# A change to a kernel

A Trainium2 kernel in Tile for eight cores. Each change is traced through the code before it is run; then its result is given, and at the end why.

## The inputs

From the reference program:

~~~python
kernel_name = 'mk_xattn_ffn_d1_seqx_r8_da9ce2'
~~~

The reference program's inputs, by name, type and shape, before any split over the cores:

~~~text
x: bfloat16 [16, 64, 128]
ctx_1024: bfloat16 [16, 64, 128]
L0_xattn_igate_kernel: bfloat16 [384, 8]
L0_xattn_igate_bias: bfloat16 [8]
L0_xattn_fgate_kernel: bfloat16 [384, 8]
L0_xattn_fgate_bias: bfloat16 [8]
L0_xattn_outnorm_weight: bfloat16 [8, 16]
L0_ffn_g1: bfloat16 [128]
L0_ffn_be1: bfloat16 [128]
L0_ffn_mix_w: bfloat16 [128, 128]
L0_ffn_mix_b: bfloat16 [128]
L0_ffn_g2: bfloat16 [128]
L0_ffn_be2: bfloat16 [128]
L0_ffn_router_w: bfloat16 [128, 8]
L0_ffn_w1: bfloat16 [8, 128, 512]
L0_ffn_b1: bfloat16 [8, 512]
L0_ffn_w2: bfloat16 [8, 512, 128]
L0_ffn_b2: bfloat16 [8, 128]
~~~

## The kernel

This version passes the check below.

~~~python
import numpy as np
from concourse import mybir
from concourse.libnrt import PhysicalAddress, get_dma_mask_from_physical, logical_to_physical_core_id
F32 = mybir.dt.float32
F16 = mybir.dt.float16
BF = mybir.dt.bfloat16
A = mybir.AluOpType
ACT = mybir.ActivationFunctionType
ENG = mybir.EngineType
X = mybir.AxisListType.X
EPS = 1e-5
def input_shard_spec():
    c = ("core_a", "core_b", "hbm")
    return {"x": (c, None, None), "ctx_1024": (c, None, None)}
def _const32():
    ident = np.eye(128, dtype=np.float32)
    eps = np.tile([[EPS * EPS / (1.0 + EPS), EPS]], (128, 1))
    j = np.concatenate([ident - 1.0 / 128, np.full((128, 1), 1.0 / 128)], 1)
    return np.concatenate([eps, j], 1).astype(np.float32)
def _const16():
    k = np.arange(128)
    same_b = k[:, None] // 64 == k[None] // 64
    lsel = -((k[:, None, None] % 64 == np.arange(8)[None, :, None]) & same_b[:, None, :]).astype(np.float16)
    return lsel.reshape(128, -1)
def kernel(tc, ins, outs):
    nc = tc.nc
    out = outs[0]
    ins = {k: a[tuple([slice(None)] * len(a.shape))] for k, a in ins.items()}
    v, s, g, t = nc.vector, nc.scalar, nc.gpsimd, nc.tensor
    NB, S, E = 2, 64, 128
    H, DH = 8, 16
    NE, FF = 8, 512
    P = "L0_ffn_"
    n32j = nc.inline_tensor(_const32(), name="pack32j")
    n16 = nc.inline_tensor(_const16(), name="pack16")
    B2 = [slice(0, 64), slice(64, 128)]
    with (
        tc.sbuf_pool(name="const", bufs=1) as cp,
        tc.sbuf_pool(name="work", bufs=1) as wp,
        tc.sbuf_pool(name="hbuf", bufs=1) as hp,
        tc.psum_pool(name="banks", bufs=1) as qp,
    ):
        def ct(name, shape, dt=F32):
            return cp.tile(shape, dt, name=name)
        def wt(name, shape, dt=F32):
            return wp.tile(shape, dt, name=name)
        psum = qp.tile([128, 8, 512], F32, name="psum")
        def ps(bank, shape):
            if len(shape) == 2:
                return psum[:, bank, 0:shape[1]]
            return psum[:, bank, 0:shape[1] * shape[2]].rearrange("p (a b) -> p a b", a=shape[1])
        xs = wt("xs", [128, E], BF)
        cx = wt("cx", [128, E], BF)
        wg = ct("wg", [128, 2, 3, H], BF)
        bg = ct("bg", [128, 2, H], BF)
        tri_t = ct("tri", [128, 128])
        id_t = ct("id32", [128, 128])
        tri, id32 = tri_t[:], id_t[:]
        k32j = ct("k32j", [128, 131])
        epsA, epsB, jm = k32j[:, 0:1], k32j[:, 1:2], k32j[:, 2:131]
        k16 = ct("k16", [128, 1024], F16)
        lsel = k16[:].rearrange("p (h t) -> p h t", h=H)
        msk = ct("msk", [128, S], BF)
        onw = ct("onw", [128, H, DH], BF)
        mixw = ct("mixw", [128, E], BF)
        cols = ct("cols", [128, 3], BF)
        be2c = ct("be2c", [128, 1], BF)
        w1 = ct("w1", [128, NE, FF], BF)
        w2 = ct("w2", [128, NE, 4, E], BF)
        b1r = ct("b1r", [128, FF], BF)
        kmb = ct("kmb", [128, H], BF)
        b1z = ct("b1z", [128, FF], BF)
        rw = ct("rw", [128, NE], BF)
        b2r = ct("b2r", [128, E], BF)
        idb = ct("idb", [128, 128], BF)
        jnk = ct("jnk", [128, 8])
        neg = ct("neg", [128, S])
        every = wt("every", [128, 8, E], BF)
        cmh = ct("cmh", [128, 128], F16)
        mh = ct("mh", [128, 1])
        vb = wt("vb", [128, NB, H, 34], BF)
        jb = ct("jb", [128, 128], BF)
        idh = ct("idh", [128, 128], F16)
        fi = wt("fi", [128, 2, 64])
        sp = wt("sp", [128, 64])
        x3x = wt("x3x", [128, E + 1])
        x3c = x3x[:, 0:E]
        g2r = ct("g2r", [128, E], BF)
        dbe = ct("dbe", [128, 128], BF)
        one = ct("one", [128, 128], BF)
        with tc.manual_schedule(engines={ENG.PE, ENG.Activation, ENG.DVE, ENG.Pool, ENG.SP}):
            v.memset(b1z[:], 0.0)
            v.memset(idb[:], 0.0)
            v.memset(b1r[:], 0.0)
            v.memset(b2r[:], 0.0)
            v.memset(cmh[:], 0.0)
            nc.sync.dma_start(out=xs[:], in_=ins["x"].rearrange("b s e -> (b s) e"))
            s.dma_start(out=cx[:], in_=ins["ctx_1024"].rearrange("b s e -> (b s) e"))
            nc.sync.dma_start(out=wg[:, 0], in_=ins["L0_xattn_fgate_kernel"].rearrange("(c p) h -> p c h", p=128))
            nc.sync.dma_start(out=bg[:, 0], in_=ins["L0_xattn_fgate_bias"].partition_broadcast(128))
            nc.sync.dma_start(out=wg[:, 1], in_=ins["L0_xattn_igate_kernel"].rearrange("(c p) h -> p c h", p=128))
            nc.sync.dma_start(out=k16[:], in_=n16[:, :])
            nc.sync.dma_start(out=bg[:, 1], in_=ins["L0_xattn_igate_bias"].partition_broadcast(128))
            nc.sync.dma_start(out=onw[:], in_=ins["L0_xattn_outnorm_weight"].partition_broadcast(128))
            nc.sync.dma_start(out=k32j[:], in_=n32j[:, :])
            nc.sync.dma_start(out=mixw[:], in_=ins[P + "mix_w"])
            for j, k in enumerate(["g1", "be1", "mix_b"]):
                nc.sync.dma_start(out=cols[:, j:j + 1], in_=ins[P + k].unsqueeze(1))
            nc.sync.dma_start(out=be2c[:], in_=ins[P + "be2"].unsqueeze(1))
            nc.sync.dma_start(out=g2r[:], in_=ins[P + "g2"].partition_broadcast(128))
            nc.sync.dma_start(out=b1r[0:NE], in_=ins[P + "b1"])
            nc.sync.dma_start(out=rw[:], in_=ins[P + "router_w"])
            for q_ in range(2):
                es = slice(4 * q_, 4 * q_ + 4)
                nc.sync.dma_start(out=w1[:, es], in_=ins[P + "w1"][es].rearrange("e d f -> d e f"))
                nc.sync.dma_start(out=w2[:, es], in_=ins[P + "w2"][es].rearrange("e (p c) d -> p e c d", c=4))
            nc.sync.dma_start(out=b2r[0:NE], in_=ins[P + "b2"])
            wz = b1z[:]
            def warm(tile, n, w=128):
                for _ in range(n):
                    t.matmul(tile[:, 0:w], lhsT=wz[:, 0:128], rhs=wz[:, 0:w], start=True, stop=True, skip_group_check=True)
            wp0 = ps(4, [128, 512])
            warm(wp0, 4, 512)
            g.affine_select(out=idb[:], in_=idb[:], compare_op=A.not_equal, fill=1.0, base=0,
                            pattern=[[-1, 128]], channel_multiplier=1)
            v.memset(kmb[:], 0.25)
            v.memset(id32, 0.0)
            v.memset(tri, 1.0)
            v.memset(msk[:], 0.0)
            g.affine_select(out=kmb[:], in_=kmb[:], compare_op=A.is_ge, fill=0.0, base=0,
                            pattern=[[-DH, H]], channel_multiplier=1)
            g.affine_select(out=kmb[:], in_=kmb[:], compare_op=A.is_ge, fill=0.0, base=DH - 1,
                            pattern=[[DH, H]], channel_multiplier=-1)
            for b in range(NB):
                g.affine_select(out=msk[B2[b]], in_=msk[B2[b]], compare_op=A.is_ge, fill=-30000.0, base=0,
                                pattern=[[1, S]], channel_multiplier=-1)
            g.affine_select(out=tri, in_=tri, compare_op=A.is_ge, fill=0.0, base=0,
                            pattern=[[1, 128]], channel_multiplier=-1)
            g.affine_select(out=id32, in_=id32, compare_op=A.not_equal, fill=1.0, base=0,
                            pattern=[[-1, 128]], channel_multiplier=1)
            v.memset(jnk[:], 1.0)
            s.activation(out=jnk[:, 0:1], in_=jnk[:, 7:8], func=ACT.Softplus)
            v.memset(mh[:], -0.5)
            v.memset(vb[:], 0.0)
            v.memset(fi[:], 0.0)
            v.memset(sp[:], 0.0)
            v.memset(neg[:], -3.0e38)
            v.memset(one[:], 1.0)
            v.memset(x3x[:, E:E + 1], (E * EPS) ** 0.5)
            for b in range(NB):
                v.memset(vb[B2[b], b, :, 32:33], 1.0)
                v.memset(vb[B2[b], b, :, 33:34], -1.0)
            g.memset(every[:], 0.0)
            def stats(src, nm):
                st = wt(nm + "_st", [128, 6])
                mv = wt(nm + "_mv", [128, 2])
                v.bn_stats(out=st[:], in_=src)
                v.bn_aggr(out=mv[:], in_=st[:])
                return mv
            px = ps(0, [128, 128])
            t.matmul(px, lhsT=xs[:], rhs=idb[:], start=True, stop=True)
            xT = wt("xT", [128, 128], BF)
            s.copy(xT[:], px[:])
            mv0 = stats(xs[:], "x0")
            v.memset(tri_t[0:64, 64:128], 0.0)
            ve0 = wt("ve0", [128, 1])
            v.tensor_scalar(out=ve0[:], in0=mv0[:, 1:2], scalar1=EPS, scalar2=None, op0=A.add)
            rs0 = wt("rs0", [128, 1])
            g.tensor_tensor(out=rs0[:], in0=ve0[:], in1=mh[:], op=A.pow)
            v.tensor_scalar(out=jb[:], in0=idb[:], scalar1=-1.0 / 128, scalar2=None, op0=A.add)
            warm(wp0, 3)
            pk = ps(1, [128, 128])
            t.matmul(pk, lhsT=cx[:], rhs=idb[:], start=True, stop=True)
            kT = wt("kT", [128, 128], BF)
            s.copy(kT[:], pk[:])
            c3 = cx[:].rearrange("p (h d) -> p h d", h=H)
            vs = wt("vs", [128, H])
            cg = wt("cg", [128, 2, H])
            wc = ct("wc", [128, 2, H], F16)
            q = wt("q", [128, E], F16)
            def values(b):
                v.scalar_tensor_tensor(out=vb[B2[b], b, :, 0:16], scalar=-1.0 / DH, op0=A.mult, op1=A.add,
                                       in0=vs[B2[b]].unsqueeze(2).to_broadcast([64, H, DH]), in1=c3[B2[b]])
            NA = 4
            halves = ((0, NA), (NA, H - NA))
            pas = [ps(5, [128, NA, S]), ps(6, [128, H - NA, S])]
            def mask(k):
                t.matmul(pas[k][:], lhsT=idb[:], rhs=msk[:].unsqueeze(1).to_broadcast([128, halves[k][1], S]), start=True,
                         stop=False, skip_group_check=True)
            pws = [ps(2, [128, H]), ps(3, [128, H])]
            pcgs = {}
            def gate_w(k):
                t.matmul(pws[k][:], lhsT=jb[:], rhs=wg[:, k, 0], start=True, stop=True)
                v.tensor_copy(wc[:, k], pws[k][:])
            def gate_c(k):
                p = pcgs[k] = ps(7, [128, H])
                t.matmul(p[:], lhsT=kT[:], rhs=wg[:, k, 1], start=True, stop=False)
                t.matmul(p[:], lhsT=kT[:], rhs=wg[:, k, 2], start=False, stop=True)
            def gate_x(k):
                p = ps((2, 3)[k], [128, H])
                t.matmul(p[:], lhsT=xT[:], rhs=wc[:, k], start=True, stop=True)
                v.scalar_tensor_tensor(out=fi[:, k, 0:H], in0=p[:], scalar=rs0[:], in1=cg[:, k], op0=A.mult, op1=A.add)
            warm(wp0, 1)
            gate_w(0)
            mask(0)
            gate_c(0)
            v.tensor_reduce(out=vs[:], in_=c3, axis=X, op=A.add)
            v.tensor_tensor(out=cg[:, 0], in0=pcgs[0][:], in1=bg[:, 0], op=A.add)
            warm(wp0, 1, 64)
            gate_x(0)
            s.activation(out=sp[:, 0:H], in_=fi[:, 0, 0:H], func=ACT.Softplus, scale=-1.0)
            s.preload_act_table_set("natural_log_exp_and_others")
            mask(1)
            gate_w(1)
            gate_c(1)
            v.tensor_copy(cg[:, 1], pcgs[1][:])
            values(0)
            warm(wp0, 3)
            gate_x(1)
            warm(wp0, 1)
            v.tensor_scalar(out=q[:], in0=xs[:], scalar1=mv0[:, 0:1], scalar2=rs0[:], op0=A.subtract, op1=A.mult)
            values(1)
            psc = ps(7, [128, H, S])
            pga = ps(0, [128, S])
            for b in range(NB):
                t.matmul(pga[B2[b]], lhsT=sp[:], rhs=tri[:, B2[b]], start=True, stop=False)
            for b in range(NB):
                t.matmul(pga[B2[b]], lhsT=fi[:, 1], rhs=id32[:, B2[b]], start=False, stop=True)
            m1 = wt("m1", [128, S], BF)
            v.tensor_tensor_scan(out=m1[:], data0=pga[:], data1=neg[:], initial=-3.0e38, op0=A.max, op1=A.max)
            pat = ps(2, [128, H])
            t.matmul(pat[:], lhsT=tri, rhs=sp[:, 0:H], start=True, stop=True)
            pq = ps(1, [128, 128])
            t.matmul(pq[:], lhsT=q[:], rhs=idb[:], start=True, stop=True)
            qT = wt("qT", [128, 128], F16)
            s.copy(qT[:], pq[:])
            ncs = wt("ncs", [128, H])
            v.tensor_copy(ncs[:], pat[:])
            at = wt("at", [128, H])
            v.tensor_tensor(out=at[:], in0=ncs[:], in1=fi[:, 1, 0:H], op=A.add)
            ahl = wt("ahl", [128, 2, H - NA], BF)
            v.tensor_copy(ahl[:, 0], at[:, NA:H])
            v.tensor_tensor(out=ahl[:, 1], in0=at[:, NA:H], in1=ahl[:, 0], op=A.subtract)
            v.tensor_tensor(out=ncs[:], in0=ncs[:], in1=bg[:, 1], op=A.subtract)
            for pa, (h0, n) in zip(pas, halves):
                for h in range(n):
                    t.matmul(pa[:, h], lhsT=lsel[:, h0 + h], rhs=m1[:], start=False, stop=True, skip_group_check=True)
            kblk = wt("kblk", [128, H, 128], BF)
            g.tensor_tensor(out=kblk[:], in0=kT[:].unsqueeze(1).to_broadcast([128, H, 128]),
                            in1=kmb[:].unsqueeze(2).to_broadcast([128, H, 128]), op=A.mult)
            for b in range(NB):
                g.tensor_tensor(out=vb[B2[b], b, :, 16:32], in0=vb[B2[b], b, :, 0:16], in1=onw[B2[b]], op=A.mult)
            for h in range(H):
                for b in range(NB):
                    t.matmul(psc[B2[b], h], lhsT=kblk[:, h, B2[b]], rhs=qT[:, B2[b]], start=True, stop=True, skip_group_check=True)
            for k in range(2):
                t.matmul(pas[1][:], lhsT=idb[:], rhs=ahl[:, k].unsqueeze(2).to_broadcast([128, H - NA, S]),
                         start=False, stop=True, skip_group_check=True)
            pn = ps(3, [128, H])
            for b in range(NB):
                t.matmul(pn[B2[b]], lhsT=m1[:], rhs=lsel[:, :, 64 * b], start=True, stop=True, skip_group_check=True)
            ncm = wt("ncm", [128, H])
            v.tensor_tensor(out=ncm[:], in0=pn[:], in1=ncs[:], op=A.add)
            ex = wt("ex", [128, H, S])
            cT = wt("cT", [128, H, S], F16)
            en = wt("en", [128, H])
            for h in range(NA):
                s.activation(out=ex[:, h], in_=pas[0][:, h], func=ACT.Exp, bias=at[:, h:h + 1])
            s.activation(out=ex[:, NA:H], in_=pas[1][:], func=ACT.Exp)
            s.activation(out=en[:], in_=ncm[:], func=ACT.Exp)
            for hs in (slice(0, 2), slice(2, NA), slice(NA, H)):
                v.tensor_tensor(out=cT[:, hs], in0=psc[:, hs], in1=ex[:, hs], op=A.mult)
            enp = wt("enp", [128, H])
            v.tensor_scalar(out=enp[:], in0=en[:], scalar1=1e-6, scalar2=None, op0=A.add)
            wp1 = ps(0, [128, 512])
            warm(wp1, 6)
            phA = ps(4, [128, H, DH])
            phB = ps(2, [128, H, 18])
            for hr in (range(0, NA), range(NA, H)):
                for o, c in ((phA, slice(0, 16)), (phB, slice(16, 34))):
                    for h in hr:
                        for b in range(NB):
                            t.matmul(o[B2[b], h], lhsT=cT[:, h], rhs=vb[:, b, h, c], start=True, stop=True, skip_group_check=True)
                if hr[0] == 0:
                    warm(wp1, 4)
            t1 = ct("t1", [128, E])
            g.tensor_tensor(out=t1[:], in0=id32, in1=mixw[:], op=A.add)
            g1s = ct("g1s", [128, 1])
            g.tensor_scalar(out=g1s[:], in0=cols[:, 0:1], scalar1=float((1.0 + EPS) ** -0.5), scalar2=None, op0=A.mult)
            jg = ct("jg", [128, E + 1])
            g.tensor_scalar(out=jg[:, 0:E], in0=jm[:, 0:E], scalar1=g1s[:], scalar2=None, op0=A.mult)
            g.tensor_copy(jg[:, E:E + 1], cols[:, 1:2])
            c32 = ct("c32", [128, 1])
            g.tensor_copy(c32[:], cols[:, 2:3])
            g.tensor_tensor(out=dbe[:], in0=idb[:], in1=be2c[:].to_broadcast([128, 128]), op=A.mult)
            pA1 = ps(0, [128, E + 1])
            t.matmul(pA1[:], lhsT=t1[:], rhs=jg[:], start=True, stop=True)
            px2 = ps(4, [128, 128])
            p1s = {}
            PB = (5, 6, 7, 0, 1, 2, 3, 4)
            def pbank(e, bank):
                p1s[e] = ps(bank, [128, 512])
            pbank(0, 5)
            warm(p1s[0], 4)
            sq = wt("sq", [128, H, DH])
            s.activation(out=sq[:], in_=phA[:], func=ACT.Square, scale=0.25)
            t.matmul(px2[:], lhsT=xs[:], rhs=idb[:], start=True, stop=False)
            nx = wt("nx", [128, H])
            v.tensor_reduce(out=nx[:], in_=phB[:, :, 16:18], axis=X, op=A.max)
            n1 = wt("n1", [128, H])
            v.scalar_tensor_tensor(out=n1[:], in0=nx[:], scalar=1e-6, in1=enp[:], op0=A.add, op1=A.max)
            a1t = ct("a1t", [128, E])
            s.copy(a1t[:], pA1[:, 0:E])
            ssq = wt("ssq", [128, H])
            v.tensor_reduce(out=ssq[:], in_=sq[:], axis=X, op=A.add)
            n2 = wt("n2", [128, H])
            v.scalar_tensor_tensor(out=n2[:], in0=n1[:], scalar=1e-6, in1=n1[:], op0=A.mult, op1=A.mult)
            den = wt("den", [128, H])
            v.tensor_tensor(out=den[:], in0=n2[:], in1=ssq[:], op=A.add)
            ldh = wt("ldh", [128, H])
            s.activation(out=ldh[:], in_=den[:], func=ACT.Ln)
            rh = wt("rh", [128, H])
            s.activation(out=rh[:], in_=ldh[:], func=ACT.Exp, scale=-0.5)
            rc = ct("rc", [128, 1])
            v.tensor_scalar(out=rc[:], in0=pA1[:, E:E + 1], scalar1=c32[:, 0:1], scalar2=None, op0=A.add)
            pgj = ps(1, [128, 2, E + 1])
            t.matmul(pgj[:, 0], lhsT=a1t[:], rhs=jm, start=True, stop=True)
            t.matmul(pgj[:, 1], lhsT=rc[:].to_broadcast([128, 128]), rhs=jm, start=True, stop=True)
            warm(p1s[0], 2)
            gj = ct("gj", [128, E + 1], F16)
            s.copy(gj[:], pgj[:, 0])
            crow = ct("crow", [128, E + 1])
            s.copy(crow[:], pgj[:, 1])
            ya = wt("ya", [128, H, DH], F16)
            v.tensor_tensor(out=ya[:], in0=phB[:, :, 0:16], in1=rh[:].unsqueeze(2).to_broadcast([128, H, DH]), op=A.mult)
            x2 = wt("x2", [128, E], F16)
            v.tensor_tensor(out=x2[:], in0=ya[:].rearrange("p h d -> p (h d)"), in1=xs[:], op=A.add)
            def bias1(e, cs=(0, 1, 2, 3)):
                for c in cs:
                    t.matmul(p1s[e][:, 128 * c:128 * c + 128], lhsT=b1r[:, c::4], rhs=idb[:, e:e + 1].to_broadcast([128, 128]),
                             start=(c == cs[0]), stop=False, skip_group_check=True)
            t.matmul(px2[:], lhsT=ya[:].rearrange("p h d -> p (h d)"), rhs=idb[:], start=False, stop=True)
            warm(p1s[0], 4)
            x2T = wt("x2T", [128, 128], F16)
            s.copy(x2T[:], px2[:])
            mv2 = stats(x2[:], "x2")
            pp = ps(3, [128, E + 1])
            t.matmul(pp[:], lhsT=x2T[:], rhs=gj[:], start=True, stop=True)
            for e in range(5):
                if e:
                    pbank(e, PB[e])
                bias1(e)
            pbank(5, PB[5])
            pbank(6, PB[6])
            pbank(7, PB[7])
            bias1(7, (2, 3))
            ldz = wt("ldz", [128, 1])
            s.activation(out=ldz[:], in_=mv2[:, 1:2], func=ACT.Ln, bias=epsB)
            rsz = wt("rsz", [128, 1])
            s.activation(out=rsz[:], in_=ldz[:], func=ACT.Exp, scale=-0.5)
            ld2 = wt("ld2", [128, 1])
            s.activation(out=ld2[:], in_=mv2[:, 1:2], func=ACT.Ln, bias=epsA)
            rs2 = wt("rs2", [128, 1])
            s.activation(out=rs2[:], in_=ld2[:], func=ACT.Exp, scale=-0.5)
            x2c = wt("x2c", [128, E], F16)
            v.tensor_scalar(out=x2c[:], in0=x2[:], scalar1=mv2[:, 0:1], scalar2=None, op0=A.subtract)
            zc = wt("zc", [128, E])
            v.scalar_tensor_tensor(out=zc[:], in0=x2c[:], scalar=rsz[:], in1=crow[:, 0:E], op0=A.mult, op1=A.add)
            v.scalar_tensor_tensor(out=x3c[:, 0:E], in0=pp[:, 0:E], scalar=rs2[:], in1=zc[:], op0=A.mult, op1=A.add)
            xsq = wt("xsq", [128, E + 1])
            ss3 = wt("ss3", [128, 1])
            v.scalar_tensor_tensor(out=xsq[:], in0=x3x[:], scalar=1.0, in1=x3x[:], op0=A.mult, op1=A.mult, accum_out=ss3[:])
            ld3 = wt("ld3", [128, 1])
            s.activation(out=ld3[:], in_=ss3[:], func=ACT.Ln, scale=1.0 / E)
            rs3 = wt("rs3", [128, 1])
            s.activation(out=rs3[:], in_=ld3[:], func=ACT.Exp, scale=-0.5)
            s.activation(out=jnk[:, 0:1], in_=rs3[:], func=ACT.Silu, scale=0.0)
            v.tensor_copy(idh[:], idb[:])
            x3h = wt("x3h", [128, E], F16)
            v.tensor_tensor(out=x3h[:], in0=x3c[:], in1=g2r[:], op=A.mult)
            dg3 = wt("dg3", [128, 128], F16)
            v.tensor_scalar(out=dg3[:], in0=idh[:], scalar1=rs3[:], scalar2=None, op0=A.mult)
            mn3 = wt("mn3", [128, 1])
            v.tensor_scalar(out=mn3[:], in0=pp[:, E:E + 1], scalar1=rs2[:], scalar2=crow[:, E:E + 1], op0=A.mult, op1=A.add)
            pn3 = p1s[7][:, 0:128]
            t.matmul(pn3, lhsT=dbe[:], rhs=one[:], start=False, stop=False, skip_group_check=True)
            t.matmul(pn3, lhsT=x3h[:], rhs=dg3[:], start=False, stop=True, skip_group_check=True)
            bias1(5)
            bias1(6)
            n3T = wt("n3T", [128, 128], F16)
            v.tensor_copy(n3T[:], pn3)
            hes, p2s = {}, {}
            def up(e, cs=(0, 1, 2, 3)):
                for c in cs:
                    t.matmul(p1s[e][:, 128 * c:128 * c + 128], lhsT=w1[:, e, c::4], rhs=n3T[:], start=False, stop=True,
                             skip_group_check=True)
            def hidden(*es):
                he = hp.tile([128, len(es), 512], BF, name=f"he{es[0]}")
                s.activation(out=he[:], in_=psum[:, PB[es[0]]:PB[es[0]] + len(es)], func=ACT.Silu)
                for k, e in enumerate(es):
                    hes[e] = he[:, k]
            def down(e):
                p2 = p2s[e] = ps(PB[e], [128, E])
                for c in range(4):
                    t.matmul(p2[:], lhsT=hes[e][:, 128 * c:128 * c + 128], rhs=w2[:, e, c], start=(c == 0), stop=(c == 3))
            def add(e, acc, o=None):
                o = hp.tile([128, E], F32, name=f"acc{e}") if o is None else o
                v.scalar_tensor_tensor(out=o[:], in0=p2s[e][:], scalar=cmb[:, e:e + 1], in1=acc[:], op0=A.mult, op1=A.add)
                return o
            pl = p1s[7][:, 128:128 + NE]
            t.matmul(pl[:], lhsT=n3T[:], rhs=rw[:], start=False, stop=True, skip_group_check=True)
            up(0)
            hidden(0)
            mx = wt("mx", [128, 8])
            v.max(out=mx[:], in_=pl[:])
            dl = wt("dl", [128, NE])
            v.tensor_scalar(out=dl[:], in0=pl[:], scalar1=mx[:, 0:1], scalar2=None, op0=A.subtract)
            th = wt("th", [128, NE])
            s.activation(out=th[:], in_=dl[:], func=ACT.Tanh, scale=0.5)
            up(1)
            up(2)
            hidden(1, 2)
            acc0 = wt("acc0", [128, E])
            v.scalar_tensor_tensor(out=acc0[:], in0=x3c[:], scalar=mn3[:], in1=x2[:], op0=A.add, op1=A.add)
            dn = wt("dn", [128, NE])
            v.tensor_scalar(out=dn[:], in0=th[:], scalar1=-1.0, scalar2=1.0, op0=A.mult, op1=A.add)
            rdn = wt("rdn", [128, NE])
            v.reciprocal(rdn[:], dn[:])
            pe = wt("pe", [128, NE])
            sm = wt("sm", [128, 1])
            v.scalar_tensor_tensor(out=pe[:], in0=th[:], scalar=1.0, in1=rdn[:], op0=A.add, op1=A.mult, accum_out=sm[:])
            cb = wt("cb", [128, NE])
            v.scalar_tensor_tensor(out=cb[:], in0=pl[:], scalar=mx[:, 1:2], in1=pe[:], op0=A.is_ge, op1=A.mult)
            rsm = wt("rsm", [128, 1])
            v.reciprocal(rsm[:], sm[:])
            cmb = wt("cmb", [128, NE])
            v.tensor_scalar(out=cmb[:], in0=cb[:], scalar1=rsm[:], scalar2=None, op0=A.mult)
            v.tensor_copy(cmh[:, 0:NE], cmb[:])
            cbT = wt("cbT", [128, 128], F16)
            up(3)
            up(4)
            hidden(3, 4)
            down(0)
            up(5)
            up(6)
            hidden(5)
            hidden(6)
            accA = add(0, acc0)
            down(1)
            accB = hp.tile([128, E], F32, name="accB")
            v.tensor_scalar(out=accB[:], in0=p2s[1][:], scalar1=cmb[:, 1:2], scalar2=None, op0=A.mult)
            down(2)
            accA = add(2, accA)
            up(7, (2, 3))
            bias1(7, (0, 1))
            up(7, (0, 1))
            hidden(7)
            pcb = ps(PB[0], [128, 128])
            t.matmul(pcb[:], lhsT=cmh[:], rhs=idb[:], start=True, stop=True)
            v.tensor_copy(cbT[:], pcb[:])
            down(3)
            accB = add(3, accB)
            down(4)
            accA = add(4, accA)
            psb = ps(PB[1], [128, E])
            t.matmul(psb[:], lhsT=cbT[:], rhs=b2r[:], start=True, stop=True)
            nb = wt("nb", [128, E])
            v.tensor_tensor(out=nb[:], in0=psb[:], in1=accB[:], op=A.add)
            tot = wt("tot", [128, E])
            v.tensor_tensor(out=tot[:], in0=nb[:], in1=accA[:], op=A.add)
            down(5)
            tot = add(5, tot)
            mine = wt("mine", [128, E], BF)
            down(6)
            tot = add(6, tot)
            down(7)
            add(7, tot, mine)
        with tc.collective(replica_groups=[list(range(8))], shared_outs=[every[:]], sems=1) as cc:
            (recv,) = cc.sems
            for arm in tc.SwitchCoreId([ENG.Pool], n=128):
                rank = arm.logical % 8
                root = PhysicalAddress.from_phys(logical_to_physical_core_id(arm.logical - rank, arm.node_id_4))
                mask = get_dma_mask_from_physical(arm.pa.phys, root.phys)
                cc.remote_dma(every[:, rank], mine[:], remote_sem=recv, pid=root.pnc,
                              routing_id=root.rid, dma_engine_mask=mask)
                if rank == 0:
                    total = sum(
                        get_dma_mask_from_physical(
                            logical_to_physical_core_id(arm.logical + r, arm.node_id_4), root.phys).bit_count()
                        for r in range(8))
                    cc.wait_inc(recv, total, acquire=[every[:]])
        nc.sync.dma_start(out=out.rearrange("b s e -> (b s) e").rearrange("(k p) e -> p k e", k=8), in_=every[:])
~~~

## The check

Each version is built for the chip and then run in the instruction-level simulator with its race detector on. The run must end, and the outputs must be finite and agree with the reference within bounds. A version can fail by a data race, a semaphore race, a deadlock, NaN or inf, wrong values, a read of memory that it has not written, or a refusal by the build. The simulator fills memory that was never written with NaN and refuses most reads of bytes that still belong to an earlier tile. Tile gives a tile its slot at its first write; tiles of one tag take their slots in the order in which the code first writes them, while other ready work may be reordered; a deadlock over slots is found when the kernel is built.

## Change 1, to the kernel above

~~~diff
--- before.py
+++ after.py
@@ -32,6 +32,7 @@
     NE, FF = 8, 512
     P = "L0_ffn_"
     n32j = nc.inline_tensor(_const32(), name="pack32j")
+    every = nc.dram_tensor("every", [1024, E], BF)
     n16 = nc.inline_tensor(_const16(), name="pack16")
     B2 = [slice(0, 64), slice(64, 128)]
     with (
@@ -71,11 +72,12 @@
         kmb = ct("kmb", [128, H], BF)
         b1z = ct("b1z", [128, FF], BF)
         rw = ct("rw", [128, NE], BF)
+        rwh = ct("rwh", [128, NE], BF)
         b2r = ct("b2r", [128, E], BF)
         idb = ct("idb", [128, 128], BF)
         jnk = ct("jnk", [128, 8])
         neg = ct("neg", [128, S])
-        every = wt("every", [128, 8, E], BF)
+        zz = ct("zz", [128, 1024], BF)
         cmh = ct("cmh", [128, 128], F16)
         mh = ct("mh", [128, 1])
         vb = wt("vb", [128, NB, H, 34], BF)
@@ -114,6 +116,7 @@
                 es = slice(4 * q_, 4 * q_ + 4)
                 nc.sync.dma_start(out=w1[:, es], in_=ins[P + "w1"][es].rearrange("e d f -> d e f"))
                 nc.sync.dma_start(out=w2[:, es], in_=ins[P + "w2"][es].rearrange("e (p c) d -> p e c d", c=4))
+            nc.sync.dma_start(out=every[:, :].rearrange("(p k) e -> p (k e)", k=8), in_=zz[:])
             nc.sync.dma_start(out=b2r[0:NE], in_=ins[P + "b2"])
             wz = b1z[:]
             def warm(tile, n, w=128):
@@ -150,7 +153,7 @@
             for b in range(NB):
                 v.memset(vb[B2[b], b, :, 32:33], 1.0)
                 v.memset(vb[B2[b], b, :, 33:34], -1.0)
-            g.memset(every[:], 0.0)
+            g.memset(zz[:], 0.0)
             def stats(src, nm):
                 st = wt(nm + "_st", [128, 6])
                 mv = wt(nm + "_mv", [128, 2])
@@ -290,6 +293,7 @@
             jg = ct("jg", [128, E + 1])
             g.tensor_scalar(out=jg[:, 0:E], in0=jm[:, 0:E], scalar1=g1s[:], scalar2=None, op0=A.mult)
             g.tensor_copy(jg[:, E:E + 1], cols[:, 1:2])
+            g.tensor_scalar(out=rwh[:], in0=rw[:], scalar1=0.5, scalar2=None, op0=A.mult)
             c32 = ct("c32", [128, 1])
             g.tensor_copy(c32[:], cols[:, 2:3])
             g.tensor_tensor(out=dbe[:], in0=idb[:], in1=be2c[:].to_broadcast([128, 128]), op=A.mult)
@@ -408,66 +412,60 @@
                 v.scalar_tensor_tensor(out=o[:], in0=p2s[e][:], scalar=cmb[:, e:e + 1], in1=acc[:], op0=A.mult, op1=A.add)
                 return o
             pl = p1s[7][:, 128:128 + NE]
-            t.matmul(pl[:], lhsT=n3T[:], rhs=rw[:], start=False, stop=True, skip_group_check=True)
+            t.matmul(pl[:], lhsT=n3T[:], rhs=rwh[:], start=False, stop=True, skip_group_check=True)
             up(0)
-            hidden(0)
             mx = wt("mx", [128, 8])
             v.max(out=mx[:], in_=pl[:])
-            dl = wt("dl", [128, NE])
-            v.tensor_scalar(out=dl[:], in0=pl[:], scalar1=mx[:, 0:1], scalar2=None, op0=A.subtract)
             th = wt("th", [128, NE])
-            s.activation(out=th[:], in_=dl[:], func=ACT.Tanh, scale=0.5)
+            s.activation(out=th[:], in_=pl[:], func=ACT.Tanh, scale=-1.0, bias=mx[:, 0:1])
+            hidden(0)
             up(1)
             up(2)
             hidden(1, 2)
             acc0 = wt("acc0", [128, E])
             v.scalar_tensor_tensor(out=acc0[:], in0=x3c[:], scalar=mn3[:], in1=x2[:], op0=A.add, op1=A.add)
             dn = wt("dn", [128, NE])
-            v.tensor_scalar(out=dn[:], in0=th[:], scalar1=-1.0, scalar2=1.0, op0=A.mult, op1=A.add)
-            rdn = wt("rdn", [128, NE])
-            v.reciprocal(rdn[:], dn[:])
+            v.tensor_scalar(out=dn[:], in0=th[:], scalar1=1.0, scalar2=None, op0=A.add)
             pe = wt("pe", [128, NE])
             sm = wt("sm", [128, 1])
-            v.scalar_tensor_tensor(out=pe[:], in0=th[:], scalar=1.0, in1=rdn[:], op0=A.add, op1=A.mult, accum_out=sm[:])
+            v.scalar_tensor_tensor(out=pe[:], in0=th[:], scalar=1.0, in1=dn[:], op0=A.subtract, op1=A.divide, accum_out=sm[:])
             cb = wt("cb", [128, NE])
             v.scalar_tensor_tensor(out=cb[:], in0=pl[:], scalar=mx[:, 1:2], in1=pe[:], op0=A.is_ge, op1=A.mult)
-            rsm = wt("rsm", [128, 1])
-            v.reciprocal(rsm[:], sm[:])
             cmb = wt("cmb", [128, NE])
-            v.tensor_scalar(out=cmb[:], in0=cb[:], scalar1=rsm[:], scalar2=None, op0=A.mult)
+            v.tensor_scalar(out=cmb[:], in0=cb[:], scalar1=sm[:], scalar2=None, op0=A.divide)
             v.tensor_copy(cmh[:, 0:NE], cmb[:])
             cbT = wt("cbT", [128, 128], F16)
             up(3)
             up(4)
             hidden(3, 4)
             down(0)
+            accA = wt("accA", [128, E])
+            v.tensor_scalar(out=accA[:], in0=p2s[0][:], scalar1=cmb[:, 0:1], scalar2=None, op0=A.mult)
             up(5)
-            up(6)
             hidden(5)
-            hidden(6)
-            accA = add(0, acc0)
             down(1)
-            accB = hp.tile([128, E], F32, name="accB")
-            v.tensor_scalar(out=accB[:], in0=p2s[1][:], scalar1=cmb[:, 1:2], scalar2=None, op0=A.mult)
+            accA = add(1, accA)
             down(2)
-            accA = add(2, accA)
             up(7, (2, 3))
             bias1(7, (0, 1))
             up(7, (0, 1))
-            hidden(7)
             pcb = ps(PB[0], [128, 128])
             t.matmul(pcb[:], lhsT=cmh[:], rhs=idb[:], start=True, stop=True)
             v.tensor_copy(cbT[:], pcb[:])
-            down(3)
-            accB = add(3, accB)
-            down(4)
-            accA = add(4, accA)
+            up(6)
+            hidden(6)
+            hidden(7)
             psb = ps(PB[1], [128, E])
             t.matmul(psb[:], lhsT=cbT[:], rhs=b2r[:], start=True, stop=True)
             nb = wt("nb", [128, E])
-            v.tensor_tensor(out=nb[:], in0=psb[:], in1=accB[:], op=A.add)
+            v.tensor_tensor(out=nb[:], in0=psb[:], in1=acc0[:], op=A.add)
+            accA = add(2, accA)
+            down(3)
+            accB = add(3, nb)
+            down(4)
+            accA = add(4, accA)
             tot = wt("tot", [128, E])
-            v.tensor_tensor(out=tot[:], in0=nb[:], in1=accA[:], op=A.add)
+            v.tensor_tensor(out=tot[:], in0=accA[:], in1=accB[:], op=A.add)
             down(5)
             tot = add(5, tot)
             mine = wt("mine", [128, E], BF)
@@ -475,18 +473,20 @@
             tot = add(6, tot)
             down(7)
             add(7, tot, mine)
-        with tc.collective(replica_groups=[list(range(8))], shared_outs=[every[:]], sems=1) as cc:
-            (recv,) = cc.sems
+        with tc.collective(replica_groups=[list(range(8))], shared_outs=[every[:, :]], sems=2) as cc:
             for arm in tc.SwitchCoreId([ENG.Pool], n=128):
                 rank = arm.logical % 8
-                root = PhysicalAddress.from_phys(logical_to_physical_core_id(arm.logical - rank, arm.node_id_4))
-                mask = get_dma_mask_from_physical(arm.pa.phys, root.phys)
-                cc.remote_dma(every[:, rank], mine[:], remote_sem=recv, pid=root.pnc,
-                              routing_id=root.rid, dma_engine_mask=mask)
+                phys = [logical_to_physical_core_id(arm.logical - rank + r, arm.node_id_4) for r in range(8)]
+                root = PhysicalAddress.from_phys(phys[0])
+                masks = [get_dma_mask_from_physical(p, phys[0]) for p in phys]
+                cc.remote_dma(every[128 * rank:128 * rank + 128, :], mine[:], remote_sem=cc.sems[rank // 4], pid=root.pnc,
+                              routing_id=root.rid, dma_engine_mask=masks[rank])
                 if rank == 0:
-                    total = sum(
-                        get_dma_mask_from_physical(
-                            logical_to_physical_core_id(arm.logical + r, arm.node_id_4), root.phys).bit_count()
-                        for r in range(8))
-                    cc.wait_inc(recv, total, acquire=[every[:]])
-        nc.sync.dma_start(out=out.rearrange("b s e -> (b s) e").rearrange("(k p) e -> p k e", k=8), in_=every[:])
+                    for k in range(2):
+                        total = sum(m.bit_count() for m in masks[4 * k:4 * k + 4])
+                        cc.wait_inc(cc.sems[k], total, acquire=[every[512 * k:512 * k + 512, :]])
+        flat = out.rearrange("b s e -> (b s) e")
+        for k, q_ in enumerate((nc.sync, s)):
+            rows = slice(512 * k, 512 * k + 512)
+            q_.dma_start(out=flat[rows].rearrange("(p k) e -> p (k e)", k=32),
+                         in_=every[rows, :].rearrange("(p k) e -> p (k e)", k=32))
~~~

### Trace

1. The diff, hunk by hunk.
- `every` leaves the work pool and becomes a DRAM tensor of [1024, 128] bf16.
- New tiles in the const pool are `rwh` [128, 8] bf16 and `zz` [128, 1024] bf16. The SBUF tile `every` (also 1024 bf16 per partition) goes away.
- A DMA on the SP queue copies `zz` to all of `every`, placed before the `b2r` load.
- `g.memset(every[:], 0.0)` becomes `g.memset(zz[:], 0.0)`, at its old place.
- `rwh = 0.5 * rw` is computed on GpSimd.
- The router uses `rwh`. Tanh takes `pl` (bank 4) directly with scale -1 and bias `mx`. The two reciprocals become divides, and `hidden(0)` moves after Tanh.
- The expert tail is reordered: `accA`, `accB`, `pcb` (bank 5), `psb` (bank 6), and `up(6)` and `hidden(6)` later.
- The collective has two semaphores, contiguous row blocks in DRAM, two waits, and two output DMAs on SP and Activation.

2. Space. `zz` takes 2048 bytes per partition, and the removed `every` took 2048. `rwh` adds 16 bytes before padding, and `accA` in the work pool is 512 bytes. `rdn`, `rsm`, `dl` and the hp tile `accB` go, so growth is small and no sum is needed.

3. Who writes `zz` before its first read? In code order the mentions of `zz` are:
- `zz = ct("zz", [128, 1024], BF)`, which writes nothing;
- `nc.sync.dma_start(out=every[:, :].rearrange("(p k) e -> p (k e)", k=8), in_=zz[:])`, a read of all 128 × 2048 bytes;
- `g.memset(zz[:], 0.0)`, the only write.
The leading memsets cover `b1z`, `idb`, `b1r`, `b2r` and `cmh`, not `zz`. Between the DMA and the memset come the warm matmuls, the affine selects and many Vector memsets, none of which touches `zz`.

4. Could the memset be ordered before the DMA anyway? Dependencies are derived from accesses in the order in which the code makes them. A read followed by a write gives a write-after-read edge, so the memset waits for the DMA and never the reverse. The block is also `manual_schedule` with SP and Pool listed. No semaphore makes SP wait for Pool here, so on every schedule that respects the edge the DMA reads `zz` first. The tile gets its slot at its first write, and at this read it has had none. The bytes are unwritten, and the suspicion stands.

5. Does the old `every` excuse this? In the version before, `g.memset(every[:], 0.0)` came before the remote writes and the final output DMA, so it was a write before any read. The new DMA is inserted about 35 lines above the memset. The pattern is new.

6. What would follow if the read went through? The `zz` source would be NaN fill, and `every` in DRAM would hold NaN on each core. On rank 0 all eight blocks are then overwritten by `cc.remote_dma(every[128 * rank:128 * rank + 128, :], ...)`. On ranks 1 to 7 nothing else writes their own `every`, so their output DMAs would read NaN. That is a second symptom of the same fault, met later than the read.

7. Router arithmetic. `pl` now holds l/2; halving bf16 weights is exact. th = tanh(m/2 - l/2) = -tanh((l-m)/2). Then (th - 1)/(th + 1) = -(1 - th)/(1 + th) = -exp(l - m). `sm` is the negative sum, and `cb / sm` has both signs negative, giving a positive weight. At l = m, th = 0 and pe = -1, so no division by zero occurs; for l far below m, th tends to 1 and the divisor to 2. The comparison with `mx[:, 1:2]` uses the same halved scale. The bias `mx[:, 0:1]` is a [128, 1] SBUF pointer, which the Trainium skill's page "ScalarE: Activation LUTs" allows. The values close.

8. `rwh` is written by GpSimd from `rw`, SBUF to SBUF. `rw` was loaded by an earlier line, and the matmul reading `rwh` comes much later in the code. This closes.

9. Banks in the tail, with PB = (5, 6, 7, 0, 1, 2, 3, 4).
- `down(0)` writes bank 5 after `hidden(0)`, and `accA` reads it before `pcb` writes bank 5.
- `down(1)` writes bank 6, `add(1, accA)` reads it, then `psb` writes bank 6.
- `down(2)` writes bank 7, read by the later `add(2, accA)`, with nothing on bank 7 between.
- `up(6)` accumulates on bank 3, whose `bias1(6)` came earlier, and `hidden(6)` follows it; `pp` on bank 3 was read much earlier by its consumers in code order.
- `bias1(7, (0, 1))` uses `start=True` on bank 4 columns 0 and up, which clears the bank's bits. `up(7, (2, 3))` is complete by then and is not accumulated onto again. `pl` in columns 128 to 135 has been read for the last time by `cb`, earlier in the code.

10. Sum of terms. `accA` holds experts 0, 1, 2 and 4; `nb` holds `psb` plus `acc0`, and `accB` adds expert 3. `tot` joins both, then experts 5, 6 and 7 follow. Every term enters once. `cbT` is written before `psb` reads it. This closes.

11. Collective. Rank r increments `cc.sems[r // 4]`, and the totals sum masks 0..3 and 4..7. Each semaphore has one wait with the full total, as the Trainium skill's page "DMA: Bandwidth & Descriptors" requires of a completion wait. Rows 128·rank to 128·rank + 127 go to ranks 0, 3 and 7 as 0..127, 384..511 and 896..1023, which the two acquires cover.

12. Output. The old layout put `every[p, k]` at row 128k + p, and the new row 128·rank + p is the same row. Each half has 512 rows as 16 partitions of 32·128 elements on both sides, so shapes match. Whether the DRAM zeroing is ordered against peers' writes rests on `shared_outs`, whose code is not printed.

13. Weighing. The router, banks, sums and indices hold. The certain fault is the DMA that reads `zz` before `g.memset(zz[:], 0.0)`, on every core and every schedule. It is met near the start, as a read of bytes never written; NaN read by the output DMAs of ranks 1 to 7 would be the later form. A failure by reading unwritten memory is forecast.

Verdict before the run: it reads memory that it has not written, or goes out of bounds (chance of passing: 4 in 100).

### Result

The version read memory that it had not written, or went out of bounds.

~~~text
concourse.bass_interp.WorkerFailure: Worker process crashed during simulation: 1 (exit code 1), 2 (exit code 1), 3 (exit code 1), 4 (exit code 1), 5 (exit code 1), 6 (exit code 1), 7 (exit code 1), 8 (exit code 1)
Worker 1 raised RuntimeError: Attempt to read data for sbuf tensor zz_131 (id: 30) accessed memory that's uninitialized
(The other workers' errors are in this exception's `raised`, and on stderr.)
~~~

## Trying a fix

Steps 3 and 4 of the trace found this fault. The message's `zz_131` (id 30) is the SBUF tile `zz`, the `in_` of the DMA to `every`; all eight workers crashed, numbers 1 to 8. The repair must place the zero fill ahead of that read.

~~~diff
--- before.py
+++ after.py
@@ -97,4 +97,5 @@
             v.memset(b2r[:], 0.0)
             v.memset(cmh[:], 0.0)
+            g.memset(zz[:], 0.0)
             nc.sync.dma_start(out=xs[:], in_=ins["x"].rearrange("b s e -> (b s) e"))
             s.dma_start(out=cx[:], in_=ins["ctx_1024"].rearrange("b s e -> (b s) e"))
@@ -154,5 +155,4 @@
                 v.memset(vb[B2[b], b, :, 32:33], 1.0)
                 v.memset(vb[B2[b], b, :, 33:34], -1.0)
-            g.memset(zz[:], 0.0)
             def stats(src, nm):
                 st = wt(nm + "_st", [128, 6])
~~~

The one write of `zz` now precedes its one read, so the SP queue's DMA waits for GpSimd and copies zeros. No tile or count is added. The `b2r` load behind that DMA is needed only near the end. The remaining risk is what the first fault hid: whether the collective accepts `every` as a plain DRAM tensor and orders its zeroing before the peers' writes. The router and bank arithmetic hold, so a pass is likely. Chance of passing: 82 in 100.

The patched version stopped with an error in the simulator.

~~~text
concourse.bass_interp.WorkerFailure: Worker process crashed during simulation: 1 (exit code 1), 2 (exit code 1), 3 (exit code 1), 4 (exit code 1), 5 (exit code 1), 6 (exit code 1), 7 (exit code 1), 8 (exit code 1)
Worker 1 raised NotImplementedError: DVE TensorScalarPtr wait:S[DVE_88]>=69 out=[dt.float32@pe_517_set:[[8, 128], [1, 8]], dt.float32@sm_518_set:[[1, 128], [1, 1]]] in=[dt.float32@th_499_set:[[8, 128], [1, 8]], 1, dt.float32@dn_515_set:[[8, 128], [1, 8]]] op0=AluOpType.subtract reverse0=False op1=AluOpType.divide reverse1=False apply_transpose=False is_tensor_scalar_addr=False is_scalar_tensor_tensor=True is_tensor_tensor_scan=False negate_second_output=False  update:S[DVE_88]++1 layer=timed_kernel: divide has no VectorE implementation on trn2 (neuron-cc rejects it); use GpSimd
(The other workers' errors are in this exception's `raised`, and on stderr.)
~~~

### A second try, on top of the first

The first fault is gone: no worker now names `zz_131`, and the run reaches the router, where a fault that the first one hid shows. All eight workers crashed, and Worker 1's message gives the instruction: `out` is `pe_517` with `sm_518`, the inputs are `th_499`, the immediate 1 and `dn_515`, `op0` is subtract and `op1` is divide. That is `v.scalar_tensor_tensor(out=pe[:], ...)`, where the change replaced a reciprocal and a multiply by `op1=A.divide`; VectorE has no divide on trn2. The same slip stands three statements later in the `cmb` line, with `scalar1=sm[:]` and `op0=A.divide`. A repair must supply both quotients without divide. `v.reciprocal` with `A.mult` does so on the same engine, as the passing version did, and keeps the negated form and the fused sum in `sm`; the message's own advice, GpSimd, would rest on an `accum_out` that no printed GpSimd line uses.

~~~diff
--- before.py
+++ after.py
@@ -427,11 +427,15 @@
             dn = wt("dn", [128, NE])
             v.tensor_scalar(out=dn[:], in0=th[:], scalar1=1.0, scalar2=None, op0=A.add)
+            rdn = wt("rdn", [128, NE])
+            v.reciprocal(rdn[:], dn[:])
             pe = wt("pe", [128, NE])
             sm = wt("sm", [128, 1])
-            v.scalar_tensor_tensor(out=pe[:], in0=th[:], scalar=1.0, in1=dn[:], op0=A.subtract, op1=A.divide, accum_out=sm[:])
+            v.scalar_tensor_tensor(out=pe[:], in0=th[:], scalar=1.0, in1=rdn[:], op0=A.subtract, op1=A.mult, accum_out=sm[:])
             cb = wt("cb", [128, NE])
             v.scalar_tensor_tensor(out=cb[:], in0=pl[:], scalar=mx[:, 1:2], in1=pe[:], op0=A.is_ge, op1=A.mult)
             cmb = wt("cmb", [128, NE])
-            v.tensor_scalar(out=cmb[:], in0=cb[:], scalar1=sm[:], scalar2=None, op0=A.divide)
+            rsm = wt("rsm", [128, 1])
+            v.reciprocal(rsm[:], sm[:])
+            v.tensor_scalar(out=cmb[:], in0=cb[:], scalar1=rsm[:], scalar2=None, op0=A.mult)
             v.tensor_copy(cmh[:, 0:NE], cmb[:])
             cbT = wt("cbT", [128, 128], F16)
~~~

No divide is left in the kernel. `dn` is 1 + th, at least 1 up to rounding, and `sm` is at most about -1, so both reciprocals are finite; the two negative signs still cancel in `cmb`. Two small tiles return to the work pool, as in the passing version. What remains is the part not yet reached: the remote writes into the DRAM tensor `every`, their order against its zeroing, and the two waits. These looked sound, so a pass is likely. Chance of passing: 84 in 100.

The patched version passed the check.

The run confirms that the early memset and the two reciprocals suffice together. The early memset alone was run in the first try and stopped at the divide; the patched version was not run on a chip. It cures both faults and keeps the halved router weights. The affine selects now queue behind the memset on Pool; lowering the DMA below the old memset would also supply the bytes. The second try puts the `cmb` divide "three statements later"; it is the fourth.

## Why change 1 failed

An edge follows code order, so a write that stands below a read can only be held behind it. Steps 4 and 5 give the rule and what protected the old `every`.

The second fault has another rule: on trn2 VectorE has no implementation of divide, and GpSimd is the engine that the simulator's message offers. The version before used `v.reciprocal` and `A.mult` for both quotients.

On a chip (not run) the copy would carry whatever SBUF held into `every`. Rank 0's blocks are all overwritten by the eight `cc.remote_dma` sends, but the printed code sends only to rank 0, so ranks 1 to 7 would write leftover bytes to their outputs. The harm is that those outputs are undefined, if they are used. By the message, the divides would be rejected by neuron-cc.

The trace in hindsight. The forecast was right about the first failure, and steps 3 and 4 decided it.

The trace missed the second fault. Step 7 followed the arithmetic of the divides, which holds, but did not ask whether VectorE can execute them. Step 13's "The router, banks, sums and indices hold" was therefore false for the router, and a repair of `zz` alone still failed.

Step 9's "`up(7, (2, 3))` is complete by then and is not accumulated onto again" holds: its matmuls are issued before `bias1(7, (0, 1))`, TensorE writes land in issue order, and no later matmul adds to columns 256 to 511.

Step 12 left the order of the DRAM zeroing against peers' writes to unprinted code. The patched version keeps that zeroing, and the race detector reported nothing there.

To carry over. When a change adds a DMA that reads a freshly named tile, find that tile's first write in code order and confirm that it stands above the DMA. When it also swaps an ALU operation, ask whether that engine has the operation before checking the arithmetic.
